# A change to a kernel

A Trainium2 kernel in raw Bass. Each change is traced through the code before it is run; then its result is given, and at the end why.

## The inputs

The reference program's inputs, by name, type and shape:

~~~text
x: float32 [32, 128, 128]
ctx_1024: float32 [32, 128, 128]
g_xattn: float32 [4]
g_ffn: float32 [4]
L0_xattn_Wq: float32 [128, 1024]
L0_xattn_bq: float32 [1024]
L0_xattn_Wk: float32 [128, 1024]
L0_xattn_bk: float32 [1024]
L0_xattn_Wv: float32 [128, 1024]
L0_xattn_bv: float32 [1024]
L0_xattn_Wo: float32 [1024, 128]
L0_xattn_bo: float32 [128]
L0_ffn_gate_w: float32 [8, 128]
L0_ffn_w1: float32 [8, 128, 128]
L0_ffn_b1: float32 [8, 128]
L0_ffn_w2: float32 [8, 128, 128]
L0_ffn_b2: float32 [8, 128]
L0_ffn_w3: float32 [8, 128, 128]
L0_ffn_b3: float32 [8, 128]
L0_ffn_sw1: float32 [256, 128]
L0_ffn_sw2: float32 [256, 128]
L0_ffn_sw3: float32 [128, 256]
L1_xattn_igate_kernel: float32 [384, 4]
L1_xattn_igate_bias: float32 [4]
L1_xattn_fgate_kernel: float32 [384, 4]
L1_xattn_fgate_bias: float32 [4]
L1_xattn_rms_scale: float32 [32]
L1_ffn_gate_w: float32 [8, 128]
L1_ffn_lb_bias: float32 [8]
L1_ffn_expert_gate_w: float32 [8, 64, 128]
L1_ffn_expert_up_w: float32 [8, 64, 128]
L1_ffn_expert_down_w: float32 [8, 128, 64]
L1_ffn_shared_gate_w: float32 [128, 128]
L1_ffn_shared_up_w: float32 [128, 128]
L1_ffn_shared_down_w: float32 [128, 128]
L2_xattn_ln_m_g: float32 [128]
L2_xattn_ln_m_b: float32 [128]
L2_xattn_ln_l_g: float32 [128]
L2_xattn_ln_l_b: float32 [128]
L2_xattn_Wq: float32 [128, 1024]
L2_xattn_Wkv: float32 [128, 2048]
L2_xattn_Wout: float32 [1024, 128]
L2_ffn_router_w: float32 [8, 128]
L2_ffn_router_b: float32 [8]
L2_ffn_fc1_w: float32 [8, 512, 128]
L2_ffn_fc1_b: float32 [8, 512]
L2_ffn_fc2_w: float32 [8, 128, 512]
L2_ffn_fc2_b: float32 [8, 128]
L2_ffn_layer_scale: float32 [8, 128]
L3_xattn_Wq: float32 [128, 128]
L3_xattn_Wk: float32 [128, 128]
L3_ffn_ln1_weight: float32 [128]
L3_ffn_ln1_bias: float32 [128]
L3_ffn_ln2_weight: float32 [128]
L3_ffn_ln2_bias: float32 [128]
L3_ffn_qkv_weight: float32 [192, 128]
L3_ffn_proj_weight: float32 [128, 128]
L3_ffn_router_weight: float32 [128, 8]
L3_ffn_moe_w1: float32 [8, 128, 256]
L3_ffn_moe_w2: float32 [8, 256, 128]
~~~

## The kernel

This version passes the check below. Parts that the changes do not touch are left out, as marked.

~~~python
from contextlib import ExitStack
import numpy as np
import concourse.bass as bass
from concourse import mybir
F32 = mybir.dt.float32
BF16 = mybir.dt.bfloat16
ALU = mybir.AluOpType
ACT = mybir.ActivationFunctionType
AX = mybir.AxisListType
ds = bass.ds
P = 128
NB = 32
D = 128
G4 = 4
NG = NB // G4
# ... lines 16 to 19 left out
    def __init__(self, eng, sem, base=0):
        self.eng, self.sem, self.base, self.n = eng, sem, base, 0
# ... lines 22 to 38 left out
class Space:
    def __init__(self, nc, ctx, name, k=None):
        self.nc, self.ctx, self.name = nc, ctx, name
# ... lines 42 to 46 left out
    def sb(self, name, shape, dt=F32):
        return self.ctx.enter_context(self.nc.sbuf_tensor(f"{self.name}_{name}", shape, dt))
    def ps(self, name, shape, dt=F32):
        return self.ctx.enter_context(self.nc.psum_tensor(f"{self.name}_{name}_ps", shape, dt))
    def sem(self, name):
        sem = self.sem_ctx.enter_context(self.nc.semaphore(f"{self.name}_{name}"))
        if self.sem_ctx is not self.ctx:
            self.stage.sems.append(sem)
        return sem
# ... lines 56 to 62 left out
    def _(sp):
        for sem in last:
            sp.sem_clear(sem)
# ... lines 66 to 76 left out
    def wait(self, eng):
        eng.wait_ge(self.arrived, 16 * len(self.loads))
class KeysAhead:
    def __init__(self, s, k, tiles, banks, slots):
        self.k, self.tiles, self.banks = k, tiles, banks
        self.kept = [s.sb(f"keys_kept{i}", [P, BANK]) for i in range(slots)]
        self.projected, self.taken = s.sem("keys_projected"), s.sem("keys_taken")
        self.stored = [s.sem(f"keys_stored{i}") for i in range(slots)]
    def project(self, pe, i):
        if i >= len(self.banks):
            pe.wait_ge(self.taken, i - len(self.banks) + 1)
        at = self.tiles[i] * P
# ... lines 89 to 137 left out
    f.norms = f.add(s.sb("l2_norms", [P, 4])[:, :], d["L2_norms"])
# ... lines 139 to 151 left out
    f.norms = f.add(s.sb("l3_norms", [P, 4])[:, :], d["L3_norms"])
# ... lines 153 to 158 left out
    f.rows = f.add(part(0, NB, D), d["ctx"].rearrange("b p d -> p b d"))
def row_moments(dve, link, k, some):
    late = k.late
    dif, mean, var, veps, veps2 = (t[:, some] for t in (late.dif, late.mean, late.var, late.veps, late.veps2))
    even_mean, even_m2, odd_mean, odd_m2 = (k.stats[:, some, i] for i in (1, 2, 4, 5))
# ... lines 164 to 177 left out
def normalise_twice(nc, k, name, gains, gain, shift):
    with ExitStack() as ctx:
        s = Space(nc, ctx, name, k)
        late = k.late
        mean, rstd, rstd2 = late.mean, late.rstd, late.rstd2
        halves = [slice(0, NB // 2), slice(NB // 2, NB)]
        kept_by_act = 4
        shift_by = s.sb("shift_by", [P, NB])
# ... lines 186 to 195 stand in the diff
                def make_shift(h):
                    dve.wait_ge(late.rstd_ready, 2 * h + 2)
                    dve.scalar_tensor_tensor(out=shift_by[:, halves[h]], in0=mean[:, halves[h]], scalar=-1.0,
                                             in1=rstd[:, halves[h]], op0=ALU.mult, op1=ALU.mult).then_inc(shift_ready, 1)
                link(dve.bn_stats(k.stats[:, NB - 1, :], k.x[:, NB - 1, :]))
                row_moments(dve, link, k, halves[1])
                make_shift(0)
                for g in range(NG):
# ... lines 204 to 207 left out
                    for j in range(G4):
                        t = g * G4 + j
                        dve.tensor_scalar(stage[g % 2][:, j, :], k.x[:, t, :], mean[:, t:t + 1], rstd2[:, t:t + 1],
                                          ALU.subtract, ALU.mult).then_inc(normed, 1)
# ... lines 212 to 218 stand in the diff
                    pe.wait_ge(normed, (g + 1) * G4)
                    if g >= BANKS:
                        pe.wait_ge(evacuated, g - BANKS + 1)
                    for j in range(G4):
                        ins = pe.transpose(turned_ps[g % BANKS][:, j * P:(j + 1) * P], stage[g % 2][:, j, :], k.ident[:, :])
                    ins.then_inc(turned, 1)
            @block.scalar
            def _(act):
                gains.wait(act)
                act.wait_ge(shift_ready, 1)
# ... lines 229 to 235 stand in the diff
                                   scale=gain, bias=shift).then_inc(evacuated, 1)
                keep_some(0)
                for g in range(NG):
                    if 1 <= g < kept_by_act:
                        keep_some(g)
                    take(g)
            @block.gpsimd
            def _(pool):
                row_powers(pool, k, halves[1], 2)
def normalise(nc, k, name, source="x", twice=False, gain=None, shift=None, gate_w=None, logits=None, arriving=None,
              fetch=(), gains=None, attended=None):
    with ExitStack() as ctx:
        s = Space(nc, ctx, name, k)
        raw = {"x": k.x, "rows": k.rows}[source]
        stats = s.sb("stats", [P, NB, 6])
        mean, var, dif, rstd, rstd2, veps, veps2, shift_by = (s.sb(n, [P, NB]) for n in (
# ... lines 252 to 254 left out
        scale = rstd2 if twice else rstd
        by_act = () if twice else (3,)
        kept_by_act = 5
# ... lines 258 to 264 left out
        (chain, veps_ready, rstd_ready, normed, act_normed, turned, evacuated, logit_mm, logit_out, stats_done,
         apart, mean_ready, shift_ready, rows_kept) = (s.sem(n) for n in (
             "chain", "veps_ready", "rstd_ready", "normed", "act_normed", "turned", "evacuated", "logit_mm", "logit_out",
             "stats_done", "apart", "mean_ready", "shift_ready", "rows_kept"))
        if attended is not None:
            joined, x_joined = s.sem("joined"), s.sem("x_joined")
# ... lines 271 to 273 left out
        with nc.Block() as block:
            zero_last_stage(block, k)
            @block.sync
            def _(sp):
                if arriving is not None:
                    for i, arrived in enumerate(arriving):
                        some = slice(i * NB // 4, (i + 1) * NB // 4)
                        sp.dma_start(k.x[:, some, :], k.d["x"][some].rearrange("b p d -> p b d")).then_inc(arrived, 16)
                    sp.dma_start(gates_raw[:, 0:4], k.d["g_xattn"].partition_broadcast(P)).then_inc(gates_in, 16)
                    sp.dma_start(gates_raw[:, 4:8], k.d["g_ffn"].partition_broadcast(P)).then_inc(gates_in, 16)
                    k.gates_fetch.start(sp)
                for f in fetch:
                    f.start(sp)
            @block.vector
            def _(dve):
                link = Chain(dve, chain)
                for h, half in enumerate(halves):
                    if attended is not None:
                        for g in range(half.start // G4, half.stop // G4):
                            tiles = slice(g * G4, g * G4 + G4)
                            dve.tensor_tensor(k.rows[:, tiles, :], k.rows[:, tiles, :], attended[:, tiles, :], ALU.add
                                              ).then_inc(joined, 1)
# ... lines 296 to 301 left out
                    even_mean, even_m2, odd_mean, odd_m2 = (stats[:, half, i] for i in (1, 2, 4, 5))
# ... lines 303 to 333 left out
                if attended is not None:
                    for g in range(NG):
                        tiles = slice(g * G4, g * G4 + G4)
# ... lines 337 to 345 left out
            def _(pe):
# ... lines 347 to 355 left out
                def route(g):
                    pe.wait_ge(evacuated, g + 1)
                    for t in range(g * G4, (g + 1) * G4):
                        at = t % (NB // 2)
                        ins = pe.matmul(logit_ps[t // (NB // 2)][:, at * E:(at + 1) * E], k.cols[:, t * P:(t + 1) * P],
                                        gate_w, start=True, stop=True)
# ... lines 362 to 373 left out
            def _(act):
                if gain is not None:
                    gains.wait(act)
# ... lines 377 to 379 left out
                def keep_some(g):
                    act.wait_ge(shift_ready, g // (NG // 2) + 1)
                    for t in range(g * G4, (g + 1) * G4):
                        act.activation(k.rows[:, t, :], raw[:, t, :], ACT.Identity, scale=rstd[:, t:t + 1],
                                       bias=shift_by[:, t:t + 1]).then_inc(rows_kept, 1)
                def norm_some(g):
                    act.wait_ge(shift_ready, g // (NG // 2) + 1)
                    if g >= 2:
                        act.wait_ge(turned, g - 1)
                    for j in by_act:
                        t = g * G4 + j
                        act.activation(stage[g % 2][:, j, :], raw[:, t, :], ACT.Identity, scale=scale[:, t:t + 1],
                                       bias=shift_by[:, t:t + 1]).then_inc(act_normed, 1)
                def take(g):
                    act.wait_ge(turned, g + 1)
                    place = k.cols[:, g * BANK:(g + 1) * BANK]
                    if gain is None:
                        act.activation(place, turned_ps[g % BANKS][:, :], ACT.Copy).then_inc(evacuated, 1)
                    else:
                        act.activation(place, turned_ps[g % BANKS][:, :], ACT.Identity, scale=gain, bias=shift
                                       ).then_inc(evacuated, 1)
# ... lines 401 to 408 left out
            def _(pool):
# ... lines 410 to 424 left out
                for h, half in enumerate(halves):
                    pool.wait_ge(veps_ready, h * powers + 1)
                    pool.tensor_tensor(rstd[:, half], veps[:, half], k.neg_half[:, half], ALU.pow).then_inc(rstd_ready, 1)
                    if twice:
                        pool.wait_ge(veps_ready, (h + 1) * powers)
# ... lines 430 to 436 stand in the diff
        s = Space(nc, ctx, name, k)
        mean, var, dif, scale, veps, shift_by = (s.sb(n, [P, NB]) for n in ("mean", "var", "dif", "scale", "veps", "shift_by"))
        parts = [slice(i, i + 2 * G4) for i in range(0, NB, 2 * G4)]
        by_act = (0, 3) if gain is None else (3,)
# ... lines 441 to 443 left out
        WARM = 0 if gate_w is None else 24
# ... lines 445 to 447 left out
        (chain, veps_ready, rstd_ready, scale_ready, normed, act_normed, turned, evacuated, logit_mm, logit_out) = (
            s.sem(n) for n in ("chain", "veps_ready", "rstd_ready", "scale_ready", "normed", "act_normed", "turned",
                               "evacuated", "logit_mm", "logit_out"))
        def normed_at(g):
            return k.rows[:, g * G4:(g + 1) * G4, :] if keep_rows else stage[g % 2][:, :, :]
        with nc.Block() as block:
            zero_last_stage(block, k)
            @block.sync
            def _(sp):
                for f in fetch:
                    f.start(sp)
# ... lines 459 to 465 stand in the diff
                link(dve.scalar_tensor_tensor(out=dif[:, :], in0=dif[:, :], scalar=0.25, in1=dif[:, :],
                                              op0=ALU.mult, op1=ALU.mult))
                link(dve.tensor_scalar(mean[:, :], mean[:, :], 0.5, None, ALU.mult))
# ... lines 469 to 475 left out
                for g in range(NG):
                    if g % 2 == 0:
                        some = parts[g // 2]
                        dve.wait_ge(rstd_ready, g // 2 + 1)
                        dve.scalar_tensor_tensor(out=shift_by[:, some], in0=mean[:, some], scalar=-1.0,
                                                 in1=scale[:, some], op0=ALU.mult, op1=ALU.mult).then_inc(scale_ready, 1)
                    if not keep_rows and g >= 2:
# ... lines 483 to 489 stand in the diff
                        dve.wait_ge(logit_mm, NG // 2 * (half + 1))
                        dve.tensor_copy(logits[:, half * NB // 2:(half + 1) * NB // 2, :],
# ... lines 492 to 494 left out
            def _(pe):
                def turn(g):
                    pe.wait_ge(normed, (g + 1) * len(by_dve))
                    pe.wait_ge(act_normed, (g + 1) * len(by_act))
                    if g >= BANKS:
                        pe.wait_ge(evacuated, g - BANKS + 1)
# ... lines 501 to 503 left out
                def route(g):
                    pe.wait_ge(evacuated, g + 1)
                    for t in range(g * G4, (g + 1) * G4):
                        at = t % (NB // 2)
                        ins = pe.matmul(logit_ps[t // (NB // 2)][:, at * E:(at + 1) * E], columns[:, t * P:(t + 1) * P],
                                        gate_w, start=True, stop=True)
# ... lines 510 to 513 left out
                for g in range(NG):
                    turn(g)
                    if gate_w is not None and g:
                        route(g - 1)
                if gate_w is not None:
# ... lines 519 to 525 stand in the diff
                    if not keep_rows and g >= 2:
# ... lines 527 to 533 stand in the diff
                    turned_cols = turned_ps[g % BANKS][:, :]
                    if tiled:
# ... lines 536 to 539 left out
                    if gain is None:
                        act.activation(place, turned_cols, ACT.Copy).then_inc(evacuated, 1)
                    else:
                        act.activation(place, turned_cols, ACT.Identity,
                                       scale=gain, bias=shift).then_inc(evacuated, 1)
# ... lines 545 to 551 left out
            def _(pool):
                pool.wait_ge(veps_ready, 1)
                for some in parts:
                    pool.tensor_tensor(scale[:, some], veps[:, some], k.neg_half[:, some], ALU.pow).then_inc(rstd_ready, 1)
def l0_attention(nc, k):
    H, DK = 16, 64
    C = H * DK // P
    SC = 1.0 / DK ** 0.5
    BODY, LAST_LAG = 2, 2
    LOOPS = (NB - 1 - LAST_LAG) // BODY
    with ExitStack() as ctx:
# ... lines 563 to 565 left out
        two = range(2)
# ... lines 567 to 587 left out
        def wait(eng, sem, q, per_tile, value):
            n = q * (BODY * per_tile) + value
            if not isinstance(q, int) or n >= 1:
                eng.wait_ge(sem, n)
        def schedule(eng, steps):
            def run(q, c):
                for step, behind in steps:
                    if not isinstance(q, int) or 0 <= q * BODY + c - behind < NB:
                        step(q, c - behind)
            for c in range(-1, LAST_LAG):
                run(0, c)
            with eng.Fori(0, LOOPS) as q:
                for c in range(LAST_LAG, LAST_LAG + BODY):
                    run(q, c)
            for c in range(LAST_LAG, NB + LAST_LAG - LOOPS * BODY):
                run(LOOPS, c)
# ... lines 604 to 608 left out
            def _(sp):
                def load(q, c):
                    wait(sp, v_mm, q, 2, 2 * (c - 1))
                    sp.dma_start(c_in[c % 2][:, :], k.d["ctxT"][ds(tile(q, c), 1), :, :].rearrange("o p d -> (o p) d")
                                 ).then_inc(c_loaded[c % 2], 16)
                schedule(sp, [(load, -1)])
# ... lines 615 to 750 left out
                def measure(q, c):
                    wait(dve, x_done, q, 1, c + 1)
                    dve.bn_stats(k.stats[:, ds(tile(q, c), 1), :].rearrange("p o s -> p (o s)"),
                                 k.x[:, ds(tile(q, c), 1), :].rearrange("p o d -> p (o d)")).then_inc(k.measured, 1)
# ... lines 755 to 774 left out
        rows = s.sb("rows", [E, NB * P])
        chain, shifted, exped, mask_ready, turned, taken = (s.sem(n) for n in (
            "chain", "shifted", "exped", "mask_ready", "turned", "taken"))
# ... lines 778 to 780 left out
            def _(sp):
                for half in range(2):
                    cols = slice(half * NB // 2 * P, (half + 1) * NB // 2 * P)
                    sp.wait_ge(taken, NG // 2 * (half + 1))
                    sp.dma_start(k.code_rows[:, cols], rows[:, cols]).then_inc(k.code_out, 16)
# ... lines 786 to 803 left out
            def _(act):
                act.wait_ge(shifted, 1)
                act.activation(p[:, :, :], p[:, :, :], ACT.Exp).then_inc(exped, 1)
            @block.tensor
            def _(pe):
                pe.wait_ge(mask_ready, 1)
                for g in range(NG):
                    for j in range(G4):
                        ins = pe.transpose(turned_ps[g][0:E, j * P:(j + 1) * P], mask[:, g * G4 + j, :], k.ident[:, :])
                    ins.then_inc(turned, 1)
# ... lines 814 to 822 left out
        two = range(2)
# ... lines 824 to 826 left out
        h_ps, x3_ps, x2_ps, y_ps = ([s.ps(f"{n}{i}", [P, BANK]) for i in two] for n in ("h", "x3", "x2", "y"))
# ... lines 828 to 838 left out
            def _(sp):
                sp.wait_ge(k.code_out, 32)
                for g in range(NG):
                    i = g % 2
                    if g >= 2:
                        sp.wait_ge(xs_ready, (g - 1) * E)
                        sp.wait_ge(masked, (g - 1) * E)
                    for n in range(E // QUART):
                        sp.dma_start(code[i][:, QUART * n:QUART * (n + 1), :],
                                     k.code_rows[QUART * n:QUART * (n + 1), g * BANK:(g + 1) * BANK].partition_broadcast(P)
                                     ).then_inc(code_in[i][n], 16)
# ... lines 850 to 984 left out
                def measure(g):
                    dve.wait_ge(y_used, g + 1)
                    for t in range(g * G4, (g + 1) * G4):
                        dve.bn_stats(k.stats[:, t, :], k.x[:, t, :]).then_inc(k.measured, 1)
# ... lines 989 to 1008 left out
def l1_gates(nc, k):
    NH = 4
    with ExitStack() as ctx:
# ... lines 1012 to 1014 left out
        bias = s.sb("bias", [2 * NH, 1])
# ... lines 1016 to 1019 left out
        ctx_rows, norms = k.ctx_v_w.rows, k.l2n_w.norms
        stats = s.sb("stats", [P, NB, 6])
        mean, dif, var, rstd = (s.sb(n, [P, NB]) for n in ("mean", "dif", "var", "rstd"))
        STAGES, HALF = 4, NB // 2
        normed = [s.sb(f"normed{i}", [P, G4, D]) for i in range(STAGES)]
# ... lines 1025 to 1027 left out
        (joined, loaded, gate_mm, gate_out, spread, chain, sized, softened, ready, turned, copied) = (
            s.sem(n) for n in ("joined", "loaded", "gate_mm", "gate_out", "spread", "chain", "sized", "softened", "ready",
                               "turned", "copied"))
# ... lines 1031 to 1033 left out
            def _(sp):
                sp.dma_start(w[:, :, :], k.d["L1_gates"]).then_inc(loaded, 16)
                sp.dma_start(bias[:, :], k.d["L1_gate_bias"]).then_inc(loaded, 16)
                sp.wait_ge(gate_out, NG)
                for dst, h0 in ((ig, 0), (fg, NH)):
                    for h in range(NH):
                        sp.dma_start(dst[h:P:NH, :],
                                     gates[h0 + h:h0 + h + 1, :].rearrange("o (b s) -> o b s", b=NB)
                                     ).then_inc(spread, 16)
                sp.wait_ge(ready, 1)
                sp.dma_start(k.neg_top, neg[:, :]).then_inc(k.neg_out, 16)
            @block.gpsimd
            def _(pool):
                pool.wait_ge(var_ready, 1)
                for i in range(2):
                    half = slice(HALF * i, HALF * i + HALF)
                    pool.tensor_tensor(rstd[:, half], var[:, half], k.neg_half[:, 0:HALF], ALU.pow).then_inc(rstd_ready, 1)
# ... lines 1051 to 1153 left out
def l1_attention(nc, k):
    NH, HD = 4, 32
    SC = HD ** -0.5
    PAIRS = NB // 2
    with ExitStack() as ctx:
        s = Space(nc, ctx, "l1a", k)
        two = range(2)
        v_all = s.sb("v_all", [P, NB, NH, HD + 1])
        RING = 4
        shift = [s.sb(f"shift{i}", [P, 2, NH * P]) for i in range(RING)]
# ... lines 1164 to 1372 left out
                def measure(b):
                    dve.wait_ge(x_done, b + 1)
                    for t in (2 * b, 2 * b + 1):
                        dve.bn_stats(k.stats[:, t, :], k.x[:, t, :]).then_inc(k.measured, 1)
# ... lines 1377 to 1397 left out
        rows = s.sb("rows", [E, NB * P])
# ... lines 1399 to 1407 left out
        chain, biased, squashed, mask_ready, part_ready, turned, summed, used, act_used = (s.sem(n) for n in (
            "chain", "biased", "squashed", "mask_ready", "part_ready", "turned", "summed", "used", "act_used"))
# ... lines 1410 to 1412 left out
            def _(sp):
                for half in range(2):
                    cols = slice(half * NB // 2 * P, (half + 1) * NB // 2 * P)
                    sp.wait_ge(used, NG // 4 * (half + 1))
                    sp.wait_ge(act_used, NG // 4 * (half + 1))
                    sp.dma_start(k.mask_code[:, cols], rows[:, cols]).then_inc(k.mask_out, 16)
            @block.scalar
            def _(act):
                act.wait_ge(biased, 1)
                act.activation(p[:, :, :], p[:, :, :], ACT.Sigmoid).then_inc(squashed, 1)
                for g in range(1, NG, 2):
                    act.wait_ge(turned, g + 1)
                    act.activation(rows[:, g * BANK:(g + 1) * BANK], turned_ps[g % TURNS][0:E, :], ACT.Copy).then_inc(act_used, 1)
                act.wait_ge(act_used, NG // 2)
# ... lines 1427 to 1468 left out
def l1_mixture(nc, k):
    PAIRS, NC, RING = E // 2, E // 2 + 1, 4
# ... lines 1471 to 1474 left out
        two = range(2)
        hidden = [s.sb(f"hidden{i}", [P, NC, BANK]) for i in two]
        chosen = [s.sb(f"chosen{i}", [P, BANK]) for i in range(RING)]
        gate = [s.sb(f"gate{i}", [P, BANK]) for i in range(3)]
        g_ps, u_ps, y_ps, keys_ps = ([s.ps(f"{n}{i}", [P, BANK]) for i in two] for n in ("g", "u", "y", "keys"))
        keys = KeysAhead(s, k, range(NB), keys_ps, 4)
        stats, mean_var, veps, rstd = (s.sb(n, [P, G4, w]) for n, w in (("stats", 6), ("mean_var", 2), ("veps", 1), ("rstd", 1)))
        normed = s.sb("normed", [P, G4, D])
        gain, shift = k.l2n_w.norms[:, 2:3], k.l2n_w.norms[:, 3:4]
        x_measured, moments, veps_ready, rstd_ready, rows_ready, turned, cols_ready = (s.sem(n) for n in (
            "x_measured", "moments", "veps_ready", "rstd_ready", "rows_ready", "turned", "cols_ready"))
# ... lines 1486 to 1644 left out
def l2_attention(nc, k):
    H, DK, KV = 16, 64, 2 * P
# ... lines 1647 to 1649 left out
    BODY, FIRST, LAST_LAG = 2, 4, 2
    LOOPS = (ROUNDS - 1 - FIRST) // BODY
    TILE = 1 / BODY
    two = range(2)
    with ExitStack() as ctx:
# ... lines 1655 to 1673 left out
        def wait(eng, sem, q, per_round, value, most=None):
            n = q * int(BODY * per_round) + value
            if isinstance(q, int) and most is not None:
                n = min(n, most)
            if not isinstance(q, int) or n >= 1:
                eng.wait_ge(sem, n)
        def schedule(eng, steps):
            def run(q, c):
                for step, behind in steps:
                    if not isinstance(q, int) or 0 <= q * BODY + c - behind < ROUNDS:
                        step(q, c - behind)
            for c in range(-2, FIRST):
                run(0, c)
            with eng.Fori(0, LOOPS) as q:
                for c in range(FIRST, FIRST + BODY):
                    run(q, c)
            for c in range(FIRST, ROUNDS + LAST_LAG - LOOPS * BODY):
                run(LOOPS, c)
# ... lines 1692 to 1699 left out
        with nc.Block() as block:
            zero_last_stage(block, k)
            @block.sync
            def _(sp):
                def load(q, c, part, slot, loaded):
                    sp.dma_start(slot, k.kv_ahead[ds(q * BODY + c, 1), part, :, :].rearrange("o p n -> (o p) n")
                                 ).then_inc(loaded, 16)
                def load_keys(q, c):
                    wait(sp, s_mm, q, 4, 4 * (c - 1))
                    load(q, c, 0, kT[c % 2][:, 0, :, :].rearrange("p i s -> p (i s)"), k_loaded[c % 2])
                def load_values(q, c):
                    wait(sp, av_mm, q, 1, c - 1)
                    load(q, c, 1, v[c % 2][:, 0, :, :].rearrange("p h d -> p (h d)"), v_loaded[c % 2])
                schedule(sp, [(load_keys, -2), (load_values, 0)])
            @block.gpsimd
            def _(pool):
                def scale(q, c, a):
                    wait(pool, inv_ready, q, 2, 2 * c + a + 1)
                    p = probs[c % 2][a]
                    pool.tensor_tensor(p[:, :, :], p[:, :, :],
                                       per_row(inv[c % 2][a][:, :, :].rearrange("p i o -> p (i o)"), KV), ALU.mult
                                       ).then_inc(scaled, 1)
                def place_tile(q, c):
                    if c % 2 == 0:
                        wait(pool, v_mm, q, 2, 2 * c)
                        pool.tensor_copy(own_t[:, :], own_of(q, c)).then_inc(t_ready, 1)
                schedule(pool, [(place_tile, 1), (part(scale, 0), 0), (part(scale, 1), 0)])
# ... lines 1727 to 1813 left out
            def _(act):
                def exps(a, odd):
                    def run(q, c):
                        wait(act, nm_ready, q, 4, 4 * c + 2 * a + odd + 1)
                        wait(act, p_mm, q, 4, 4 * (c - 2) + 2 * (a + 1))
                        for i in two:
                            act.activation(probs[c % 2][a][:, 2 * i + odd, :], s_ps[a][odd][:, i * KV:(i + 1) * KV], ACT.Exp,
                                           bias=nm[c % 2][a][:, i, odd:odd + 1],
# ... lines 1822 to 1841 left out
            def _(dve):
# ... lines 1843 to 1873 left out
                def measure(q, c):
                    if c % 2:
                        wait(dve, x_done, q, 1, c + 1)
                        dve.bn_stats(k.stats[:, ds(tile(q, c), 1), :].rearrange("p o s -> p (o s)"),
                                     k.x[:, ds(tile(q, c), 1), :].rearrange("p o d -> p (o d)")).then_inc(k.measured, 1)
# ... lines 1879 to 1881 left out
def last_mixture(nc, k, name, gate, capacity, w):
    with ExitStack() as ctx:
# ... lines 1884 to 1895 left out
        o_ps = [s.ps(f"o{i}", [P, BANK]) for i in range(OB)]
        prefix_ps, total_ps = s.ps("prefix", [P, BANK]), s.ps("total", [P, BANK])
# ... lines 1898 to 1903 stand in the diff
            def _(sp):
                for g in range(NG):
                    tiles = slice(g * G4, (g + 1) * G4)
                    sp.wait_ge(added, G4 * E * (g + 1))
                    sp.dma_start(k.out[tiles].rearrange("b p d -> p b d"), k.x[:, tiles, :]).then_inc(stored, 16)
                sp.wait_ge(stored, 16 * NG)
                for f in k.fetches:
                    if f.started:
                        f.wait(sp)
            @block.gpsimd
            def _(pool):
                pool.memset(carry[:, :, :], 1.0).then_inc(filled, 1)
                pool.wait_ge(filled, 1)
                pool.memset(carry[:, :, 0:1], 0.0).then_inc(filled, 1)
# ... lines 1918 to 1972 left out
            def _(dve):
                link = Chain(dve, chain)
                link(dve.tensor_reduce(red[:, :], k.logits[:, :, :], AX.X, ALU.max))
                dve.tensor_tensor(p[:, :, :], k.logits[:, :, :], per_row(red[:, :], E), ALU.subtract).then_inc(shifted, 1)
# ... lines 1977 to 1998 left out
                link(dve.tensor_tensor(until[:, :, :], until[:, :, :], total[:, :, :], ALU.subtract))
                link(dve.tensor_tensor(place[:, :, :], by_expert(prefix_ps), until[:, :, :], ALU.add))
                link(dve.tensor_scalar(place[:, :, :], place[:, :, :], float(capacity), gate, ALU.is_le, ALU.mult))
# ... lines 2002 to 2011 stand in the diff
                                                 scalar=k.weight[:, ds(g * G4 + j, 1), u:u + 1].rearrange("p o e -> p (o e)"),
# ... lines 2013 to 2018 left out
def l3_attention(nc, k):
# ... lines 2020 to 2022 left out
    BODY = 4
    LAST_LAG = 3
    AHEAD = 4
    FIRST = BODY
    LOOPS = (NB - AHEAD - FIRST) // BODY
    GT = 2
# ... lines 2029 to 2033 left out
    with ExitStack() as ctx:
# ... lines 2035 to 2038 left out
        two = range(2)
# ... lines 2040 to 2060 left out
        stats = s.sb("stats", [P, GT, 6])
        dif, both, spread, mean, rstd, shift = (s.sb(n, [P, GT]) for n in (
            "dif", "both", "spread", "mean", "rstd", "shift"))
        normed = s.sb("normed", [P, GT, D])
# ... lines 2065 to 2090 left out
        (chain, carry_made, shifted, exped, queue_ready, counted, routed) = (s.sem(n) for n in (
            "chain", "carry_made", "shifted", "exped", "queue_ready", "counted", "routed"))
# ... lines 2093 to 2098 left out
        def wait(eng, sem, q, per_element, value):
            n = q * int(BODY * per_element) + value
            if not isinstance(q, int) or n >= 1:
                eng.wait_ge(sem, n)
        def schedule(eng, steps, loops=LOOPS, first=-AHEAD, draining=None):
# ... lines 2104 to 2136 left out
        with nc.Block() as block:
# ... lines 2138 to 2146 left out
                    sp.dma_start(v_raw[i][:, :], k.d["ctx"][ds(tile(q, c), 1), :, :].rearrange("o p d -> (o p) d")
                                 ).then_inc(v_loaded[i], 16)
# ... lines 2149 to 2509 left out
            def _(dve):
# ... lines 2511 to 2578 left out
                def divide(q, c):
# ... lines 2580 to 2585 left out
                def measure(q, g):
                    wait(dve, x_added, q, ADDS, ADDS * GT * (g + 1))
                    wait(dve, norm_step, q, NORM_STEPS * GROUP, NORM_STEPS * g)
                    for j in range(GT):
                        xt = k.x[:, ds(first_tile(q, g) + j, 1), :].rearrange("p o d -> p (o d)")
                        dve.bn_stats(stats[:, j, :], xt).then_inc(measured, 1)
# ... lines 2592 to 2611 left out
                def measure_rows(q, c):
                    early = 12
                    tiles = range(early, NB - 1) if c == NB - 1 else range(early)
                    for t in tiles:
                        dve.wait_ge(x_done, t + 1)
                        dve.bn_stats(k.stats[:, t, :], k.x[:, t, :]).then_inc(k.late.measured, 1)
                        if t == NB // 2 - 1:
                            dve.wait_ge(k.late.measured, NB // 2)
                            row_moments(dve, link, k, slice(0, NB // 2))
                schedule(dve, [(divide, 3), (for_part(cutoffs, 0), 0), (for_part(cutoffs, 1), 0),
                               (in_group(measure, 1), 1 - AHEAD)], loops=0,
                         draining=[(divide_last, 3), (negate_last, 1), (mask_last, 2), (measure_rows, 2)])
def l3_block_attention(nc, k):
# ... lines 2625 to 2630 stand in the diff
        wq, wk, wv, proj, head_of = w.wq, w.wk, w.wv, w.proj, w.head_of
        two = range(2)
        stage = [s.sb(f"stage{i}", [P, PJ, S]) for i in two]
        stage4 = [s.sb(f"stage4{i}", [P, PJ, R, S]) for i in two]
        qT, kT = [s.sb(f"qT{i}", [P, P]) for i in two], [s.sb(f"kT{i}", [P, R, P]) for i in two]
        WV = R * HD + R
        v = [s.sb(f"v{i}", [P, PJ, GK, WV]) for i in range(4)]
        own_head = s.sb("own_head", [P, R])
        own_cols = s.sb("own_cols", [P, PJ, P])
        causal = s.sb("causal", [P, GK, P])
        score = [s.sb(f"score{i}", [P, H, S]) for i in two]
        mx = [s.sb(f"mx{i}", [P, H]) for i in two]
# ... lines 2643 to 2649 stand in the diff
        o_ps = out_ps[:, 0:GK * WV].rearrange("p (g w) -> p g w", g=GK)
# ... lines 2651 to 2657 stand in the diff
             "s_out", "maxed", "shifted", "exped", "inv_ready", "p_mm", "p_ready", "o_mm", "ao_ready",
             "aoT_mm", "aoT_ready", "y_mm", "y_ready"))
        NN = P // PJ
        def wait(eng, sem, q, per_n, value):
            n = q * (BODY * per_n) + value
            if not isinstance(q, int) or n >= 1:
                eng.wait_ge(sem, n)
        def schedule(eng, steps, between=None):
# ... lines 2666 to 2673 left out
            if between is not None:
                between()
            for c in range(BODY, 2 * BODY):
                for step, behind in steps:
                    if c - behind < BODY:
                        step(NN // BODY - 1, c - behind)
        def first_position(q, c):
            return ((q * BODY + c) % NN) * PJ
        with nc.Block() as block:
# ... lines 2683 to 2705 stand in the diff
                pool.memset(causal[:, :, :], 0.0).then_inc(filled, 1)
                pool.wait_ge(filled, 2)
                pool.affine_select(out=own_head[:, :], in_=own_head[:, :], compare_op=ALU.is_ge, fill=0.0,
                                   base=0, pattern=[[-S, R]], channel_multiplier=1).then_inc(made, 1)
                pool.wait_ge(made, 1)
                pool.affine_select(out=own_head[:, :], in_=own_head[:, :], compare_op=ALU.is_ge, fill=0.0,
                                   base=S - 1, pattern=[[S, R]], channel_multiplier=-1).then_inc(made, 1)
                pool.wait_ge(made, 2)
                pool.tensor_copy(own_cols[:, :, :].rearrange("p j (g r d) -> p (j g) r d", g=GK, r=R),
                                 own_head[:, :].unsqueeze(1).unsqueeze(3).to_broadcast([P, PJ * GK, R, HD])
                                 ).then_inc(made, 1)
                for j in range(PJ):
                    pool.wait_ge(made, 3 + j)
                    part = causal[S * j:S * j + S, :, :].rearrange("p g (r t) -> p (g r) t", r=R)
                    pool.affine_select(out=part, in_=part, compare_op=ALU.is_ge, fill=-3e38,
                                       base=0, pattern=[[0, H], [-1, S]], channel_multiplier=1).then_inc(made, 1)
                pool.wait_ge(made, 3 + PJ)
# ... lines 2723 to 2725 left out
                def gather(q, c):
                    wait(pool, v_mm, q, 1, c - 1)
                    src = k.cols[:, :].rearrange("p (s t) -> p t s", s=S)[:, ds(first_position(q, c), PJ), :]
# ... lines 2729 to 2731 left out
                    pool.tensor_copy(stage4[c % 2][:, :, :, :],
                                     stage[c % 2][:, :, :].unsqueeze(2).to_broadcast([P, PJ, R, S])).then_inc(staged, 1)
                def shift(q, c):
                    t = score[c % 2]
# ... lines 2736 to 2742 stand in the diff
                def project(q, c):
                    tokens = stage[c % 2][:, :, :].rearrange("p j s -> p (j s)")
# ... lines 2745 to 2756 left out
                def scores(q, c):
# ... lines 2758 to 2760 left out
                    wait(pe, y_ready, q, 1, c - 2)
                    wait_apart(pe, k.waited_pe)
                    for j in range(PJ):
                        for g in range(GK):
                            rows = slice(32 * g, 32 * g + 32)
# ... lines 2766 to 2787 left out
                def output(q, c):
                    wait(pe, aoT_ready, q, 1, c + 1)
                    wait(pe, y_ready, q, 1, c)
                    wait(pe, s_out, q, 1, min(c + 3, NN - BODY * q) if isinstance(q, int) else c + 3)
                    wait_apart(pe, k.waited_pe)
                    pe.matmul(y_ps, aoT[:, :], proj[:, :], start=True, stop=True).then_inc(y_mm, 1)
                schedule(pe, [(scores, 0), (project, -1), (turn_out, 2), (turn_probs, 1), (values, -1), (output, 2), (apply, 1)])
            @block.scalar
            def _(act):
# ... lines 2797 to 2799 left out
                def take_p(q, c):
                    wait(act, p_mm, q, 1, c + 1)
                    wait(act, o_mm, q, 1, c)
                    act.activation(pT[:, :, :], p_ps[:, :].rearrange("p (g s) -> p g s", g=GK), ACT.Copy
                                   ).then_inc(p_ready, 1)
                def take_turned(q, c):
                    wait(act, aoT_mm, q, 1, c + 1)
                    wait(act, y_mm, q, 1, c)
# ... lines 2808 to 2815 stand in the diff
                    act.activation(qT[c % 2][:, :], q_ps, ACT.Copy).then_inc(q_ready, 1)
                schedule(act, [(take_q, -1), (take_turned, 2), (take_p, 1), (take_out, 2), (exps, 0)])
            @block.vector
            def _(dve):
                dve.wait_ge(made, 3 + PJ + 4)
                w.wait(dve)
                def take_k(q, c):
# ... lines 2823 to 2826 left out
                def take_v(q, c):
# ... lines 2828 to 2832 left out
                def soften(q, c):
# ... lines 2834 to 2840 left out
                def divide(q, c):
                    wait(dve, o_mm, q, 1, c + 1)
                    dve.reciprocal(inv[:, :, :], o_ps[:, :, R * HD:WV]).then_inc(inv_ready, 1)
                    wait(dve, inv_ready, q, 1, c + 1)
                    wait(dve, aoT_mm, q, 1, c)
# ... lines 2846 to 2852 stand in the diff
        k = Shared()
        k.fetches = []
# ... lines 2855 to 2857 left out
        k.rows = s.sb("rows", [P, NB, D])
# ... lines 2859 to 2863 left out
        k.gates_w = s.sb("gates_w", [P, 4, E])
        k.logits, k.weight = (s.sb(n, [P, NB, E]) for n in ("logits", "weight"))
        k.stats = k.logits[:, :, 0:6]
# ... lines 2867 to 2878 left out
        k.late.dif, k.late.mean, k.late.var, k.late.veps, k.late.veps2, k.late.rstd, k.late.rstd2 = (
            s.sb(f"late_{n}", [P, NB]) for n in ("dif", "mean", "var", "veps", "veps2", "rstd", "rstd2"))
# ... lines 2881 to 2900 left out
def l1_cross(nc, k):
    with ExitStack() as ctx:
        k.ctx_normed = Space(nc, ctx, "l1").sb("ctx_normed", [P, NB, P])
        l1_gates(nc, k)
        l1_attention(nc, k)
def l2_cross(nc, k):
    l2_attention(nc, k)
# ... lines 2908 to 2919 stand in the diff
    a = {n: np.asarray(v) for n, v in inputs.items()}
    a["ctx"] = a.pop("ctx_1024")
# ... lines 2922 to 2979 left out
~~~

## The check

Each version is built for the chip and then run in the instruction-level simulator with its race detector on. The run must end, and the outputs must be finite and agree with the reference within bounds. A version can fail by a data race, a semaphore race, a deadlock, NaN or inf, wrong values, a read of memory that it has not written, or a refusal by the build. The simulator fills memory that was never written with NaN and refuses most reads of bytes that still belong to an earlier tile.

## Change 1, to the kernel above

~~~diff
--- before.py
+++ after.py
@@ -186,10 +186,20 @@
         stage = [s.sb(f"stage{i}", [P, G4, D]) for i in range(2)]
         BANKS = 4
         turned_ps = [s.ps(f"turned{i}", [P, BANK]) for i in range(BANKS)]
-        (chain, normed, turned, evacuated, shift_ready, rows_kept) = (s.sem(n) for n in (
-            "chain", "normed", "turned", "evacuated", "shift_ready", "rows_kept"))
+        (chain, normed, turned, evacuated, shift_ready, kept_act, kept_dve) = (s.sem(n) for n in (
+            "chain", "normed", "turned", "evacuated", "shift_ready", "kept_act", "kept_dve"))
         with nc.Block() as block:
             zero_last_stage(block, k)
+            @block.sync
+            def _(sp):
+                for g in range(NG):
+                    tiles = slice(g * G4, (g + 1) * G4)
+                    if g < kept_by_act:
+                        sp.wait_ge(kept_act, G4 * (g + 1))
+                    else:
+                        sp.wait_ge(kept_dve, G4 * (g - kept_by_act + 1))
+                    sp.dma_start(k.residual_rows[tiles].rearrange("b p d -> p b d"), k.rows[:, tiles, :]
+                                 ).then_inc(k.residual_out, 16)
             @block.vector
             def _(dve):
                 link = Chain(dve, chain)
@@ -212,7 +222,7 @@
                 dve.wait_ge(late.rstd_ready, 4)
                 for t in range(kept_by_act * G4, NB):
                     dve.tensor_scalar(k.rows[:, t, :], k.x[:, t, :], mean[:, t:t + 1], rstd[:, t:t + 1],
-                                      ALU.subtract, ALU.mult).then_inc(rows_kept, 1)
+                                      ALU.subtract, ALU.mult).then_inc(kept_dve, 1)
             @block.tensor
             def _(pe):
                 for g in range(NG):
@@ -229,7 +239,7 @@
                 def keep_some(g):
                     for t in range(g * G4, (g + 1) * G4):
                         act.activation(k.rows[:, t, :], k.x[:, t, :], ACT.Identity, scale=rstd[:, t:t + 1],
-                                       bias=shift_by[:, t:t + 1]).then_inc(rows_kept, 1)
+                                       bias=shift_by[:, t:t + 1]).then_inc(kept_act, 1)
                 def take(g):
                     act.wait_ge(turned, g + 1)
                     act.activation(k.cols[:, g * BANK:(g + 1) * BANK], turned_ps[g % BANKS][:, :], ACT.Identity,
@@ -430,7 +440,9 @@
                         pool.tensor_tensor(rstd2[:, half], veps2[:, half], k.neg_half[:, half], ALU.pow
                                            ).then_inc(rstd_ready, 1)
 def normalise_measured(nc, k, name, twice=False, gain=None, shift=None, keep_rows=False, gate_w=None, columns=None,
-                       logits=None, fetch=(), gains=None):
+                       logits=None, fetch=(), gains=None, raw=None, stats=None):
+    raw = k.x if raw is None else raw
+    stats = k.stats if stats is None else stats
     tiled = columns is not None
     columns = columns if tiled else k.cols
     with ExitStack() as ctx:
@@ -459,7 +471,7 @@
             @block.vector
             def _(dve):
                 link = Chain(dve, chain)
-                even_mean, even_m2, odd_mean, odd_m2 = (k.stats[:, :, i] for i in (1, 2, 4, 5))
+                even_mean, even_m2, odd_mean, odd_m2 = (stats[:, :, i] for i in (1, 2, 4, 5))
                 link(dve.tensor_tensor(dif[:, :], even_mean, odd_mean, ALU.subtract))
                 link(dve.tensor_tensor(var[:, :], even_m2, odd_m2, ALU.add))
                 link(dve.tensor_tensor(mean[:, :], even_mean, odd_mean, ALU.add))
@@ -483,7 +495,7 @@
                         dve.wait_ge(turned, g - 1)
                     for j in by_dve:
                         t = g * G4 + j
-                        dve.tensor_scalar(normed_at(g)[:, j, :], k.x[:, t, :], mean[:, t:t + 1], scale[:, t:t + 1],
+                        dve.tensor_scalar(normed_at(g)[:, j, :], raw[:, t, :], mean[:, t:t + 1], scale[:, t:t + 1],
                                           ALU.subtract, ALU.mult).then_inc(normed, 1)
                 if gate_w is not None:
                     for half in range(2):
@@ -519,7 +531,7 @@
                     route(NG - 1)
             @block.scalar
             def _(act):
-                if gain is not None:
+                if gains is not None:
                     gains.wait(act)
                 def norm_some(g):
                     act.wait_ge(scale_ready, g // 2 + 1)
@@ -527,7 +539,7 @@
                         act.wait_ge(turned, g - 1)
                     for j in by_act:
                         t = g * G4 + j
-                        act.activation(normed_at(g)[:, j, :], k.x[:, t, :], ACT.Identity, scale=scale[:, t:t + 1],
+                        act.activation(normed_at(g)[:, j, :], raw[:, t, :], ACT.Identity, scale=scale[:, t:t + 1],
                                        bias=shift_by[:, t:t + 1]).then_inc(act_normed, 1)
                 def take(g):
                     act.wait_ge(turned, g + 1)
@@ -1898,6 +1910,7 @@
         (chain, filled, shifted, exped, queue_ready, counted, h_mm, act_done, o_mm, added, stored) = (s.sem(n) for n in (
             "chain", "filled", "shifted", "exped", "queue_ready", "counted", "h_mm", "act_done", "o_mm", "added",
             "stored"))
+        joined = s.sem("joined")
         with nc.Block() as block:
             zero_last_stage(block, k)
             @block.sync
@@ -2002,10 +2015,18 @@
                 link(dve.tensor_tensor(k.weight[:, :, :], place[:, :, :].rearrange("p e t -> p t e"), rest[:, :, :],
                                        ALU.mult))
                 w.wait(dve)
+                def join(g):
+                    tiles = ds(g * G4, G4)
+                    dve.scalar_tensor_tensor(out=k.x[:, tiles, :], in0=k.attended[:, tiles, 0:D], scalar=gate,
+                                             in1=k.x[:, tiles, :], op0=ALU.mult, op1=ALU.add).then_inc(joined, 1)
                 def add(g, u):
+                    if u == 0:
+                        join(g)
                     dve.wait_ge(o_mm, g * E + u + 1)
                     if u or not isinstance(g, int) or g:
                         dve.wait_ge(added, (g * E + u) * G4)
+                    if u == 0:
+                        dve.wait_ge(joined, g + 1)
                     for j in range(G4):
                         xt = k.x[:, ds(g * G4 + j, 1), :].rearrange("p o d -> p (o d)")
                         dve.scalar_tensor_tensor(out=xt, in0=o_ps[u % OB][:, j * D:(j + 1) * D],
@@ -2625,6 +2646,7 @@
     H, GK, R, HD, S, PJ = 16, 4, 4, 8, NB, 4
     SC = HD ** -0.5
     BODY = 4
+    RW = D + 6
     with ExitStack() as ctx:
         s = Space(nc, ctx, "l3b", k)
         w = k.l3b_w
@@ -2643,7 +2665,8 @@
         inv = s.sb("inv", [P, GK, R])
         pT = s.sb("pT", [P, GK, P])
         ao, aoT = s.sb("ao", [P, H, HD]), s.sb("aoT", [P, P])
-        y = [s.sb(f"y{i}", [P, D]) for i in two]
+        y = [s.sb(f"y{i}", [P, RW]) for i in range(4)]
+        residual = s.sb("residual", [P, P // PJ, D])
         s_ps = s.ps("s", [P, GK, BANK])
         qk_ps, v_ps, p_ps, out_ps = (s.ps(n, [P, BANK]) for n in ("qk", "v", "p", "out"))
         q_ps, k_ps = (qk_ps[:, i * P:(i + 1) * P] for i in range(2))
@@ -2651,7 +2674,8 @@
         aoT_ps = out_ps[:, GK * WV:GK * WV + P]
         y_ps = s_ps[:, 0, P:2 * P]
         att_in = s.sem("att_in")
-        y_stored = [s.sem(f"y_stored{i}") for i in two]
+        y_stored = [s.sem(f"y_stored{i}") for i in range(4)]
+        residual_in, y_joined, y_measured = (s.sem(n) for n in ("residual_in", "y_joined", "y_measured"))
         (filled, made, staged, k_mm, v_mm, q_ready, k_ready, v_ready, s_mm, s_out, maxed, shifted, exped,
          inv_ready, p_mm, p_ready, o_mm, ao_ready, aoT_mm, aoT_ready, y_mm, y_ready) = (s.sem(n) for n in (
              "filled", "made", "staged", "k_mm", "v_mm", "q_ready", "k_ready", "v_ready", "s_mm",
@@ -2683,23 +2707,32 @@
             zero_last_stage(block, k)
             @block.sync
             def _(sp):
+                sp.wait_ge(k.residual_out, 16 * NG)
+                for j in range(PJ):
+                    sp.dma_start(residual[S * j:S * j + S, :, :],
+                                 k.residual_rows[:, :, :].rearrange("s (c j) d -> s j c d", j=PJ)[:, j, :, :]
+                                 ).then_inc(residual_in, 16)
                 def store(q, c):
-                    wait(sp, y_ready, q, 1, c + 1)
+                    wait(sp, y_measured, q, 1, c + 1)
+                    if isinstance(q, int) and q * BODY + c >= NN - BODY:
+                        for j in range(PJ):
+                            at = first_position(q, c) + j
+                            sp.dma_start(k.attended[at:at + 1, :, :], y[c % 4][S * j:S * j + S, :]
+                                         ).then_inc(att_in, 16)
+                        return
                     dst = k.block_out[:, ds(first_position(q, c), PJ), :].rearrange("s j d -> j s d")
-                    sp.dma_start(dst, y[c % 2][:, :]).then_inc(y_stored[c % 2], 16)
+                    sp.dma_start(dst, y[c % 4][:, :]).then_inc(y_stored[c % 4], 16)
                 def stored(n):
-                    for i in two:
-                        sp.wait_ge(y_stored[i], 16 * n // 2)
+                    for i in range(4):
+                        sp.wait_ge(y_stored[i], 16 * n // 4)
                 def take_back(first, last):
                     sp.dma_start(k.attended[first * PJ:last * PJ, :, :],
                                  k.block_out[:, first * PJ:last * PJ, :].rearrange("s t d -> t s d")).then_inc(att_in, 16)
                 def take_most():
                     stored(NN - BODY)
                     take_back(0, NN - BODY)
-                schedule(sp, [(store, 2)], take_most)
-                stored(NN)
-                take_back(NN - BODY, NN)
-                sp.wait_ge(att_in, 32)
+                schedule(sp, [(store, 3)], take_most)
+                sp.wait_ge(att_in, 16 + 16 * PJ * BODY)
             @block.gpsimd
             def _(pool):
                 pool.memset(own_head[:, :], 1.0).then_inc(filled, 1)
@@ -2736,7 +2769,13 @@
                     wait(pool, maxed, q, 1, c + 1)
                     pool.tensor_tensor(t[:, :, :], t[:, :, :], per_row(mx[c % 2][:, :], S), ALU.subtract
                                        ).then_inc(shifted, 1)
-                schedule(pool, [(gather, -2), (shift, 0)])
+                def join(q, c):
+                    if isinstance(q, int) and q * BODY + c == 0:
+                        pool.wait_ge(residual_in, 16 * PJ)
+                    wait(pool, y_ready, q, 1, c + 1)
+                    rows = residual[:, ds(q * BODY + c, 1), :].rearrange("p o d -> p (o d)")
+                    pool.tensor_tensor(y[c % 4][:, 0:D], y[c % 4][:, 0:D], rows, ALU.add).then_inc(y_joined, 1)
+                schedule(pool, [(gather, -2), (join, 3), (shift, 0)])
             @block.tensor
             def _(pe):
                 w.wait(pe)
@@ -2808,8 +2847,8 @@
                     act.activation(aoT[:, :], aoT_ps, ACT.Copy).then_inc(aoT_ready, 1)
                 def take_out(q, c):
                     wait(act, y_mm, q, 1, c + 1)
-                    wait(act, y_stored[c % 2], q, 8, 16 * (c // 2))
-                    act.activation(y[c % 2][:, :], y_ps, ACT.Copy).then_inc(y_ready, 1)
+                    wait(act, y_stored[c % 4], q, 4, 16 * (c // 4))
+                    act.activation(y[c % 4][:, 0:D], y_ps, ACT.Copy).then_inc(y_ready, 1)
                 def take_q(q, c):
                     wait(act, k_mm, q, 1, c + 1)
                     wait(act, s_mm, q, 1, c - 1)
@@ -2846,7 +2885,10 @@
                     dve.tensor_tensor(ao[:, :, :].rearrange("p (g r) d -> p g r d", g=GK),
                                       o_ps[:, :, 0:R * HD].rearrange("p g (r d) -> p g r d", r=R),
                                       inv[:, :, :].unsqueeze(3).to_broadcast([P, GK, R, HD]), ALU.mult).then_inc(ao_ready, 1)
-                schedule(dve, [(soften, 0), (take_k, -1), (take_v, -1), (divide, 1)])
+                def measure(q, c):
+                    wait(dve, y_joined, q, 1, c + 1)
+                    dve.bn_stats(y[c % 4][:, D:RW], y[c % 4][:, 0:D]).then_inc(y_measured, 1)
+                schedule(dve, [(soften, 0), (take_k, -1), (take_v, -1), (measure, 3), (divide, 1)])
 def program(nc, d, out, first=0, last=99):
     with ExitStack() as ctx:
         s = Space(nc, ctx, "net")
@@ -2908,12 +2950,15 @@
 def l3_block(nc, k):
     with ExitStack() as ctx:
         norms = k.l3b_w.norms
-        k.block_out = nc.dram_tensor("block_out", (NB, P, D), F32, kind="Internal").ap()
-        k.attended = Space(nc, ctx, "l3").sb("attended", [P, NB, D])
+        k.block_out = nc.dram_tensor("block_out", (NB, P, D + 6), F32, kind="Internal").ap()
+        k.residual_rows = nc.dram_tensor("residual_rows", (NB, P, D), F32, kind="Internal").ap()
+        l3 = Space(nc, ctx, "l3")
+        k.attended = l3.sb("attended", [P, NB, D + 6])
+        k.residual_out = l3.sem("residual_out")
         normalise_twice(nc, k, "n3f", k.l3b_w, norms[:, 0:1], norms[:, 1:2])
         l3_block_attention(nc, k)
-        normalise(nc, k, "n3m", attended=k.attended, gains=k.l3b_w, source="rows", gain=norms[:, 2:3], shift=norms[:, 3:4],
-                  gate_w=k.gates_w[:, 3, :], logits=k.logits)
+        normalise_measured(nc, k, "n3m", gains=k.l3b_w, gain=norms[:, 2:3], shift=norms[:, 3:4],
+                           gate_w=k.gates_w[:, 3, :], logits=k.logits, raw=k.attended[:, :, 0:D], stats=k.attended[:, :, D:D + 6])
         last_mixture(nc, k, "l3f", k.tg[:, 7:8], -(-NB * P * 2 * 5 // (E * 4)), k.l3f_w)
 def layouts(inputs):
     import numpy as np
~~~

### Trace

1. Hunks in order.
 - `normalise_twice`: `rows_kept` splits into `kept_act` and `kept_dve`. A new sync program sends `k.rows` to DRAM `k.residual_rows` and counts `k.residual_out`.
 - `normalise_measured`: new `raw` and `stats` parameters; `gains.wait` now depends on `gains`.
 - `last_mixture`: new semaphore `joined`; `join(g)` adds gate times `k.attended[:, tiles, 0:D]` to `k.x`.
 - `l3_block_attention`: `RW` = 134, four `y` slots, `residual` [128, 32, 128], four `y_stored`, and `residual_in`, `y_joined`, `y_measured`.
 - Its sync program: loads `residual`, stores at lag 3, sends some chunks directly to `k.attended`, and ends on one `att_in` wait.
 - Pool gains `join`, DVE gains `measure`; `take_out` uses slot `c % 4`.
 - `l3_block`: wider `block_out` and `attended`, and `normalise_measured` replaces `normalise`.

2. `kept_act`: ACT runs `keep_some(0)`, then g = 1, 2, 3, giving 16 increments. The sync waits are 4, 8, 12, 16. `kept_dve`: t runs from 16 to 31, also 16 increments; for g = 4..7 the waits are 4(g-3) = 4, 8, 12, 16. Each semaphore has one incrementing engine, so a count names definite tiles.

3. Can `k.rows` be overwritten while its DMAs are in flight past the block? The attention sync program begins with `sp.wait_ge(k.residual_out, 16 * NG)` = 128, the full count of eight DMAs. `normalise_measured` runs with `keep_rows=False`, so its `normed_at` writes `stage`. No printed line writes `k.rows` in between.

4. Residual layout: a `y` partition is 32j + s, per the store `"s j d -> j s d"`. The load fills `residual[S*j:S*j+S]` with `residual_rows[s, 4c+j, d]`, shape [32, 32, 128]. This matches chunk c. Four DMAs make 64 on `residual_in`, and Pool waits 16 * PJ = 64 before chunk 0. Per the Trainium skill's DMA page, only the full count means that the data has landed, and the wait is for the full count.

5. Slot reuse of `y`: `take_out` waits `y_stored[c % 4]` for 16q + 16(c // 4). For q = 0, c = 2 this is chunk 2, slot 2, value 0, its first use. For q = 1, c = 2 it is chunk 6, value 16, after chunk 2's store. For chunk 31 it is 16 * 7 = 112, met by chunks 3, 7, ..., 27. The chain `y_ready`, `y_joined`, `y_measured`, store orders ACT, Pool, DVE and DMA on one slot. `bn_stats` writes columns 128:134 and reads 0:128, so they do not overlap.

6. Does the added Pool wait close a cycle? At time T, Pool does `join(T-3)`, then `shift(T)`. `join(T-3)` needs `take_out(T-3)`, which ACT runs at time T-1. DVE's `measure(T-3)` comes after `soften(T)` and needs that join, which precedes `shift(T)`. No cycle appears in the printed steps.

7. The end of the store schedule: NN = 32 and BODY = 4. The printed drain is `for c in range(BODY, 2 * BODY)` with `if c - behind < BODY: step(NN // BODY - 1, c - behind)`. With `behind` = 3:
 - c = 4 gives `store(7, 1)`, chunk 29.
 - c = 5 gives `store(7, 2)`, chunk 30.
 - c = 6 gives `store(7, 3)`, chunk 31.
 - c = 7 gives 4 < 4, false.
 Chunk 28 is therefore stored before `between()`, in the part of `schedule` that is left out.

8. Is `q` an integer when chunk 28 is stored? The direct path needs `isinstance(q, int) and q * BODY + c >= NN - BODY`. Lines 2666 to 2673 are not printed. The printed lines that bear on it are these. `first_position` takes `(q * BODY + c) % NN`, needed only if steps that look ahead (`gather` at -2) run past chunk 31; in the drain that is prevented by `c - behind < BODY`, so the wrap points to the last full iteration running inside a `Fori` with a register. `output` clamps its `s_out` value only for an integer `q`, and at lag 2 a register iteration reaches at most c = 5, value 8 past 24, exactly 32, so it needs no clamp. Both fit a register `q` through the last iteration, though neither proves it.

9. With a register `q` for chunk 28, `store` takes the other branch: the chunk goes to `k.block_out` positions 112..115 and adds 16 to `y_stored[0]`. `take_most` waits `stored(28)`: 16 * 28 // 4 = 112 on each slot, met by chunks 0..27. It calls `take_back(0, 28)`, positions 0..111, adding 16 to `att_in`. Chunk 28 is never taken back, since the former `take_back(NN - BODY, NN)` is removed.

10. Count of `att_in`: 16 from `take_most`, plus 3 chunks * PJ 4 * 16 = 192, total 208. The last line is `sp.wait_ge(att_in, 16 + 16 * PJ * BODY)` = 16 + 256 = 272. No other printed line increments `att_in`. Sync would stand at 208 for ever. The constant assumes four direct chunks, which the drain would deliver at lag 4; lag 3 delivers three. Only an unrolled last iteration with integer `q` would supply chunk 28's 64 increments.

11. Remaining places. `normalise_measured` reads `attended[:, :, 0:D]` and four of the six statistics; both travel with the 134-wide rows, and `stats[:, :, i]` is [128, 32]. For `gains.wait`, a caller with a gain needed `gains` before as well. For a caller with `gains` but no gain the call sites are left out.

12. `last_mixture`: `join(g)` runs on DVE before `add(g, 0)`, which waits `joined` for g + 1 before its writes to the same tiles. The store to `k.out` waits `added`, which follows. The operands of `scalar_tensor_tensor` are all SBUF from partition 0. The former update of `k.x` lies in lines left out, so equality of the gate cannot be checked.

13. Space: `residual` adds 16384 bytes per partition, `y` 1120, `attended` 768. The total cannot be formed from the printed lines.

14. Weighing: the data path, the slot counts and the residual layout close. The one place that does not close is chunk 28. If the last full iteration runs with a register, as the `% NN` wrap suggests, the final `att_in` wait needs 272 and receives 208 on every schedule. The block cannot end, so wrong rows in partitions 112..115 would never be reached. The forecast is a hang, with the left-out schedule lines as the main doubt.

Verdict before the run: it deadlocks (chance of passing: 23 in 100).

### Result

The version deadlocked.

~~~text
DeadlockException: Deadlock detected!
simulate(): machine quiescent with 5 timeline(s) still parked — deadlock:
  The program has branches, so an instruction said to be still to come may never run.
  Core 0: SP is stuck at I-22434 (UnconditionalBranch, just after kernel.py:2720): l3b_att_in (Sem134) is 208 and must be >= 272. Everything found on this core that adds to it has run; SP I-21372 (DMACopy, kernel.py:2720) is the last in program order.
  Core 0: DVE is stuck at I-22444 (EventSemaphore, just before kernel.py:475): barrier_Pool_Activation_PE_DVE_SP_release (Sem97) is 0 and must be >= 1. PL I-22449 (EventSemaphore, just before kernel.py:567) would add 4, but comes 1 instruction after I-22448, where PL is stuck; 2 more instructions would add to it.
  Core 0: ACT is stuck at I-22440 (EventSemaphore, just before kernel.py:542): barrier_Pool_Activation_PE_DVE_SP_release (Sem97) is 0 and must be >= 1. PL I-22449 (EventSemaphore, just before kernel.py:567) would add 4, but comes 1 instruction after I-22448, where PL is stuck; 2 more instructions would add to it.
  Core 0: PL is stuck at I-22448 (EventSemaphore, just before kernel.py:567): barrier_Pool_Activation_PE_DVE_SP_gather (Sem96) is 3 and must be >= 4. SP I-22445 (Drain, just before kernel.py:65) would add 1, but comes 1 instruction after I-22434, where SP is stuck; 8 more instructions would add to it.
  ... the rest is left out
~~~

## Trying a fix

Steps 7 to 10 found this: `l3b_att_in` is 208 against 272, so `(store, 3)` leaves three chunks, not four, to the integer drain. Chunk 28 took the `block_out` path. The drain needs all BODY chunks, which a store lag of 4 supplies; lowering the wait would lose chunk 28.

~~~diff
--- before.py
+++ after.py
@@ -2732,5 +2732,5 @@
                     stored(NN - BODY)
                     take_back(0, NN - BODY)
-                schedule(sp, [(store, 3)], take_most)
+                schedule(sp, [(store, 4)], take_most)
                 sp.wait_ge(att_in, 16 + 16 * PJ * BODY)
             @block.gpsimd
~~~

The drain stores chunks 28 to 31 directly: 256 increments plus 16 from `take_most` make 272. Chunks 0 to 27 give 112 on each `y_stored`, as `stored(28)` asks. `take_out` of chunk n needs the store of n - 4, two steps earlier, so the longer lag should close no cycle. The left-out start of `schedule` likely handles lag 4. Wrong values or a later race may still have been hidden. Chance of passing: 85 in 100.

The patched version passed the check.

The run confirms that lag 4 closes the count; nothing was run on a chip. The patch cures the fault: chunk 28 now goes directly to `k.attended`, and the final wait keeps its full count. It gives up one step of slack before slot reuse. "The drain needs all BODY chunks" holds only with the printed range `take_back(0, NN - BODY)`. That the left-out start of `schedule` handles lag 4 was a guess, which the pass bears out.

## Why change 1 failed

The rule, from the code, is that the final wait may not exceed the sum of all increments, so the chunks sent directly must be those that the drain calls at the store's lag. Before the change that number did not matter: `stored(NN)` and `take_back(NN - BODY, NN)` followed the drain, and two take-backs gave the 32 awaited. A chip would hang too (not run), since the wait exceeds the sum of all increments.

The trace in hindsight. The forecast was right, by the real cause. Steps 7 to 10 decided it and hold. Step 8 rested on left-out lines: the register `q` for chunk 28 was inferred from the `% NN` wrap and the unclamped `s_out` wait, and the count in the message now settles it. Step 6 found no cycle; the message agrees so far as it shows SP at its last wait. The doubts about the gate in step 12 and space in step 13 are removed by the patched version, which leaves those lines alone and passes.

To carry over. When a branch on `isinstance(q, int)` picks out the last chunks of a scheduled loop, count the chunks that the drain really calls at that step's lag; with lag 3 and a body of 4 it is three, with lag 4 it is four, and the take-back range and the final wait must agree with that number.
